# A change to a kernel

A Trainium2 kernel in Tile for eight cores. Each change is traced through the code before it is run; then its result is given, and at the end why.

## The reference

~~~python
import numpy as np
import jax
import jax.numpy as jnp
def _softmax(x, axis=-1):
    return jax.nn.softmax(x, axis=axis)
def _gelu(x):
    return jax.nn.gelu(x, approximate=True)
def _silu(x):
    return jax.nn.silu(x)
def _sigmoid(x):
    return jax.nn.sigmoid(x)
def _layernorm(x, axis=-1, eps=1e-05):
    m = jnp.mean(x, axis=axis, keepdims=True)
    v = jnp.var(x, axis=axis, keepdims=True)
    return (x - m) / jnp.sqrt(v + eps)
def _scatter_add(tgt, idx, src, axis=0):
    return tgt.at[idx].add(src)
def _segment_sum(src, seg, n):
    return jax.ops.segment_sum(src, seg, n)
kernel_name = 'mk_flamingo_gated_d1_seqx_r4_a3a7af'
def setup_float32(seed: int=0):
    np.random.seed(seed)
    _w = jnp.asarray
    def _rec_inputs():
        import jax
        import jax.numpy as jnp
        _rk = jax.random.key(0)
        x = 2.818e-05 + 1 * jax.random.normal(jax.random.fold_in(_rk, 1), (16, 256, 256), jnp.float32)
        _lenS = 256 - jax.random.randint(jax.random.fold_in(_rk, 7), (16,), 0, max(1, 256 // 4) + 1, jnp.int32)
        _lenS2 = 256 - jax.random.randint(jax.random.fold_in(_rk, 8), (16,), 0, max(1, 256 // 4) + 1, jnp.int32)
        _ctx_1024P = jax.random.normal(jax.random.fold_in(_rk, 11), (16, 16, 256), jnp.float32)
        _ctx_1024c = jax.random.dirichlet(jax.random.fold_in(_rk, 511), 0.3 * jnp.ones((16,), jnp.float32), (16, 256))
        _ctx_1024t = jnp.einsum('bsk,bkd->bsd', _ctx_1024c, _ctx_1024P)
        _ctx_1024t = _ctx_1024t * jax.lax.rsqrt(jnp.mean(jnp.square(_ctx_1024t)) + 1e-12) * 0.953939
        ctx_1024 = 7.22013e-05 + 1.00017 * (_ctx_1024t + 0.3 * jax.random.normal(jax.random.fold_in(_rk, 611), (16, 256, 256), jnp.float32))
        _g = jax.random.normal(jax.random.fold_in(_rk, 9001), (2, 1), jnp.float32)
        _g = jnp.sign(_g) * jnp.maximum(jnp.abs(_g), 1.0) + (_g == 0) * 1.0
        g_xattn = _g[0]
        g_ffn = _g[1]
        return (x, ctx_1024, g_xattn, g_ffn)
    x, ctx_1024, g_xattn, g_ffn = _rec_inputs()
    def _L0_xattn_setup():
        import jax, jax.numpy as jnp
        import numpy as np
        INPUT_SIZE = 256
        HIDDEN_SIZE = 256
        key = jax.random.key(0)
        kq, kc, k1, k2, k3 = jax.random.split(key, 5)
        B, LQ, LC = (8, 256, 512)
        q = jax.random.normal(kq, (B, LQ, INPUT_SIZE), dtype=jnp.float32)
        c = jax.random.normal(kc, (B, LC, INPUT_SIZE), dtype=jnp.float32)
        s = 1.0 / np.sqrt(INPUT_SIZE)
        wq = jax.random.normal(k1, (INPUT_SIZE, HIDDEN_SIZE), dtype=jnp.float32) * s
        wk = jax.random.normal(k2, (INPUT_SIZE, HIDDEN_SIZE), dtype=jnp.float32) * s
        wv = jax.random.normal(k3, (INPUT_SIZE, HIDDEN_SIZE), dtype=jnp.float32) * s
        return {'q': q, 'c': c, 'wq': wq, 'wk': wk, 'wv': wv}
    _L0_xattn_all = _L0_xattn_setup()
    _L0_xattn_in = {k: v for k, v in _L0_xattn_all.items() if k in ('wq', 'wk', 'wv')}
    del _L0_xattn_all
    def _L0_ffn_setup():
        import jax, jax.numpy as jnp
        import numpy as np
        TOP_K = 2
        key = jax.random.key(0)
        ks = jax.random.split(key, 5)
        B, S, D, H, E = (2, 512, 256, 704, 8)
        x = jax.random.normal(ks[0], (B, S, D), dtype=jnp.float32)
        Wg = jax.random.normal(ks[1], (E, D), dtype=jnp.float32) * 0.02
        W1 = jax.random.normal(ks[2], (E, H, D), dtype=jnp.float32) * 0.02
        W2 = jax.random.normal(ks[3], (E, H, D), dtype=jnp.float32) * 0.02
        W3 = jax.random.normal(ks[4], (E, D, H), dtype=jnp.float32) * 0.02
        return {'x': x, 'Wg': Wg, 'W1': W1, 'W2': W2, 'W3': W3}
    _L0_ffn_all = _L0_ffn_setup()
    _L0_ffn_in = {k: v for k, v in _L0_ffn_all.items() if k in ('Wg', 'W1', 'W2', 'W3')}
    del _L0_ffn_all
    return {'x': x, 'ctx_1024': ctx_1024, 'g_xattn': g_xattn, 'g_ffn': g_ffn, 'L0_xattn_wq': _L0_xattn_in['wq'], 'L0_xattn_wk': _L0_xattn_in['wk'], 'L0_xattn_wv': _L0_xattn_in['wv'], 'L0_ffn_Wg': _L0_ffn_in['Wg'], 'L0_ffn_W1': _L0_ffn_in['W1'], 'L0_ffn_W2': _L0_ffn_in['W2'], 'L0_ffn_W3': _L0_ffn_in['W3']}
def reference_float32(x, ctx_1024, g_xattn, g_ffn, L0_xattn_wq, L0_xattn_wk, L0_xattn_wv, L0_ffn_Wg, L0_ffn_W1, L0_ffn_W2, L0_ffn_W3):
    import jax
    import jax.numpy as jnp
    def _L0_xattn_ref(q, c, wq, wk, wv):
        import jax, jax.numpy as jnp
        import numpy as np
        INPUT_SIZE = 256
        HIDDEN_SIZE = 256
        Q = jnp.einsum('bld,dh->blh', c, wq)
        K = jnp.einsum('bld,dh->blh', q, wk)
        V = jnp.einsum('bld,dh->blh', q, wv)
        attn = jnp.einsum('bch,bqh->bcq', Q, K)
        attn = jax.nn.softmax(attn, axis=2)
        out = jnp.einsum('bcq,bqh->bch', attn, V)
        return out
    def _L0_ffn_ref(x, Wg, W1, W2, W3):
        import jax, jax.numpy as jnp
        import numpy as np
        TOP_K = 2
        B, S, D = x.shape
        E = Wg.shape[0]
        xt = x.reshape(B * S, D)
        scores = xt @ Wg.T
        topk_scores, topk_idx = jax.lax.top_k(scores, TOP_K)
        gate = jax.nn.silu(jnp.einsum('td,ehd->teh', xt, W1))
        up = jnp.einsum('td,ehd->teh', xt, W2)
        y = jnp.einsum('teh,edh->ted', gate * up, W3)
        onehot = jax.nn.one_hot(topk_idx, E, dtype=x.dtype)
        w = jnp.einsum('tke,tk->te', onehot, topk_scores)
        out = jnp.einsum('te,ted->td', w, y)
        return out.reshape(B, S, D)
    x = x + jnp.tanh(g_xattn[0]) * _L0_xattn_ref(ctx_1024, _layernorm(x, axis=-1), L0_xattn_wq, L0_xattn_wk, L0_xattn_wv)
    x = x + jnp.tanh(g_ffn[0]) * _L0_ffn_ref(_layernorm(x, axis=-1), L0_ffn_Wg, L0_ffn_W1, L0_ffn_W2, L0_ffn_W3)
    return x
_drawn_inputs = setup_float32
def setup_float32(seed=0):
    import zlib
    import numpy as np
    out = dict(_drawn_inputs(seed))
    spreads = {}
    factors = {'L0_ffn_Wg': 5.229, 'L0_ffn_W1': 4.704, 'L0_ffn_W2': 4.632, 'L0_ffn_W3': 4.647}
    for name, (base, spread) in spreads.items():
        noise = np.random.default_rng([zlib.crc32(name.encode()), seed]).standard_normal(out[name].shape)
        drawn = base * np.exp(spread * noise) if base else spread * noise
        out[name] = jnp.asarray(drawn.astype(out[name].dtype))
    for name, factor in factors.items():
        out[name] = (out[name] * factor).astype(out[name].dtype)
    return out
def setup_inputs():
    return {k: jnp.asarray(v).astype(jnp.bfloat16) for k, v in setup_float32(0).items()}
def reference(**inputs):
    out = reference_float32(**{k: v.astype(jnp.float32) for k, v in inputs.items()})
    return jax.tree.map(lambda v: v.astype(jnp.bfloat16), out)
~~~

## The kernel

This version passes the check below.

~~~python
import concourse.bass as bass
from concourse import mybir
from concourse.dve_ops import TENSOR_MUL_SAT
from concourse.libnrt import ArmIdentity, fabric_of
F32 = mybir.dt.float32
BF = mybir.dt.bfloat16
FH = mybir.dt.float16
I32 = mybir.dt.int32
U32 = mybir.dt.uint32
AF = mybir.ActivationFunctionType
ALU = mybir.AluOpType
AX = mybir.AxisListType
ET = mybir.EngineType
GROUPS = [list(range(8))]
BIG = 3.0e38
def input_shard_spec():
    ax = ("core_a", "core_b", "hbm")
    return {
        "x": (ax, None, None),
        "ctx_1024": (ax, None, None),
        "L0_ffn_W1": (ax, None, None),
        "L0_ffn_W2": (ax, None, None),
        "L0_ffn_W3": (ax, None, None),
    }
def chip_arms():
    arms = {}
    for k in range(128):
        a = ArmIdentity(k, n=128)
        arms[a.logical] = a
    return arms
def kernel(tc, ins, outs):
    nc = tc.nc
    x_d, c_d = ins["x"], ins["ctx_1024"]
    w1_d, w2_d, w3_d = ins["L0_ffn_W1"], ins["L0_ffn_W2"], ins["L0_ffn_W3"]
    out_d = outs[0]
    V, A, G, T, SP = nc.vector, nc.scalar, nc.gpsimd, nc.tensor, nc.sync
    arms, fab = chip_arms(), fabric_of(None)
    def root_of(arm):
        t = arms[arm.logical - arm.logical % 8].pa
        return t, fab.reachable_engines(arm.pa.rid, arm.pa.se_id, t.rid, t.se_id)
    with tc.sbuf_pool(name="sb", bufs=1) as sb, tc.psum_pool(name="ps", bufs=1) as pp:
        def tl(name, shape, dt, **kw):
            return sb.tile(shape, dt, name=name, **kw)
        bank = [pp.tile([128, 512], F32, name=f"bank{i}") for i in range(8)]
        def bv(i, dt=F32):
            return bank[i][:] if dt == F32 else bank[i][:].bitcast(dt)
        ring = [0, 6]
        def nxt():
            i = ring[0] % ring[1]
            ring[0] += 1
            return i
        with tc.manual_schedule(engines={ET.PE, ET.Activation, ET.DVE, ET.Pool}):
            wc = tl("wc", [128, 11, 256], BF)
            w3 = tl("w3", [128, 2, 704], BF, tag="r0")
            gx = tl("gx", [128, 2], BF)
            wg = tl("wg", [8, 256], BF)
            def warm(n, i):
                for _ in range(n):
                    T.matmul(bv(i), lhsT=zz[:, 0:128], rhs=zz[:], start=True, stop=True)
            wqk = tl("wqk", [128, 3, 2, 256], BF, tag="r2")
            xb = tl("xb", [128, 2, 2, 256], BF)
            cb = tl("cb", [128, 2, 2, 256], BF)
            SP.dma_start(out=wc[:, 1:6, :], in_=w1_d[0, 0:640, :].rearrange("(p j) d -> p j d", j=5))
            A.dma_start(out=wg[:], in_=ins["L0_ffn_Wg"][:, :])
            A.dma_start(out=wc[:, 6:11, :], in_=w2_d[0, 0:640, :].rearrange("(p j) d -> p j d", j=5))
            SP.dma_start(out=wc[0:64, 0, :], in_=w1_d[0, 640:704, :])
            A.dma_start(out=wc[64:128, 0, :], in_=w2_d[0, 640:704, :])
            for i, nm in ((1, "L0_xattn_wk"), (0, "L0_xattn_wq")):
                (SP, A)[i].dma_start(out=wqk[:, i, :, :], in_=ins[nm][:, :].rearrange("(t p) h -> p t h", p=128))
            SP.dma_start(out=cb[:].rearrange("p b j d -> p b (j d)"), in_=c_d[:, :, :].rearrange("b (p j) d -> p b (j d)", j=2))
            A.dma_start(out=xb[:].rearrange("p b j d -> p b (j d)"), in_=x_d[:, :, :].rearrange("b (p j) d -> p b (j d)", j=2))
            SP.dma_start(out=wqk[:, 2, :, :], in_=ins["L0_xattn_wv"][:, :].rearrange("(t p) h -> p t h", p=128))
            SP.dma_start(out=w3[:], in_=w3_d[0, :, :].rearrange("(t p) h -> p t h", p=128))
            cs, xs = [cb[:, b] for b in range(2)], [xb[:, b] for b in range(2)]
            idb = tl("idb", [128, 128], BF)
            idh = tl("idh", [128, 128], FH)
            ones = tl("ones", [128, 128], BF)
            tri = tl("tri", [128, 128], BF)
            io256 = tl("io256", [128, 256], BF)
            io512 = tl("io512", [128, 512], FH)
            io8 = tl("io8", [128, 8], F32)
            iof = tl("iof", [128, 512], F32, tag="q1")
            zz = tl("zz", [128, 512], BF)
            mh = tl("mh", [128, 4], F32)
            z8 = tl("z8", [128, 8], F32)
            ci = tl("ci", [128, 4], I32)
            wT = tl("wT", [128, 22, 128], BF)
            w3T = tl("w3T", [128, 6, 2, 128], BF)
            WT1 = tl("WT1", [128, 8, 1280], BF)
            WT2 = tl("WT2", [128, 8, 1536], BF)
            W3 = tl("W3", [128, 8, 1536], BF)
            ev = tl("ev", [128, 8, 2, 2, 256], BF)
            V.memset(zz[:], 0.0)
            V.memset(mh[:], -0.5)
            V.memset(z8[:], 0.0)
            for i, v in enumerate((1, 2, 256, 272)):
                V.memset(ci[:, i:i + 1], v)
            G.memset(ones[:], 1.0)
            G.affine_select(out=idb[:], in_=ones[:], compare_op=ALU.is_equal, fill=0.0, base=0,
                            pattern=[[1, 128]], channel_multiplier=-1)
            G.memset(w3T[64:128, 5, :, :], 0.0)
            G.dma_start(out=gx[:, 0:1], in_=ins["g_xattn"][:].unsqueeze(0).broadcast_to([128, 1]))
            G.dma_start(out=gx[:, 1:2], in_=ins["g_ffn"][:].unsqueeze(0).broadcast_to([128, 1]))
            G.tensor_copy(out=idh[:], in_=idb[:])
            G.affine_select(out=tri[:], in_=ones[:], compare_op=ALU.is_ge, fill=0.0, base=0,
                            pattern=[[1, 128]], channel_multiplier=-1)
            for i in range(8):
                T.matmul(bv(i), lhsT=zz[:, 0:128], rhs=zz[:], start=True, stop=True)
            def w_tr(blocks, eng, o0):
                p = bv(nxt(), BF)
                for i, (t, j) in enumerate(blocks):
                    T.transpose(p[:, i * 128:(i + 1) * 128], wc[:, j, t * 128:(t + 1) * 128], idb[:])
                n = len(blocks)
                eng(out=wT[:, o0:o0 + n, :].rearrange("p j q -> p (j q)"), in_=p[:, 0:n * 128])
            gs = tl("gs", [8, 1], F32)
            wgc = tl("wgc", [8, 256], F32)
            wgh = tl("wgh", [8, 2, 256], BF)
            wgT = tl("wgT", [128, 2, 2, 8], BF)
            V.tensor_reduce(out=gs[:], in_=wg[:], axis=AX.X, op=ALU.add)
            V.tensor_scalar(out=gs[:], in0=gs[:], scalar1=-1.0 / 256, scalar2=None, op0=ALU.mult)
            V.tensor_scalar(out=wgc[:], in0=wg[:], scalar1=gs[:], scalar2=None, op0=ALU.add)
            V.tensor_copy(out=wgh[:, 0, :], in_=wgc[:])
            V.tensor_tensor(out=wgh[:, 1, :], in0=wgc[:], in1=wgh[:, 0, :], op=ALU.subtract)
            th = tl("th", [128, 2], F32)
            A.activation(out=th[:], in_=gx[:], func=AF.Tanh)
            wcoll = tc.collective(replica_groups=GROUPS, shared_outs=[WT1[:], WT2[:], W3[:]], sems=3, stream="w")
            wcc = wcoll.__enter__()
            w_tr([(0, j) for j in range(1, 6)], V.tensor_copy, 0)
            w_tr([(1, j) for j in range(1, 6)], V.tensor_copy, 5)
            winc1 = wcc.remote_dma_broadcast_einops(
                WT1[:], wT[:, 0:10, :].rearrange("p j q -> p (j q)"), remote_sem=wcc.sems[0], repeat="R p f -> S p R f")
            w_tr([(0, j) for j in range(6, 11)], A.copy, 12)
            w_tr([(1, j) for j in range(6, 11)], V.tensor_copy, 17)
            w_tr([(0, 0), (1, 0)], A.copy, 10)
            winc2 = wcc.remote_dma_broadcast_einops(
                WT2[:], wT[:, 10:22, :].rearrange("p j q -> p (j q)"), remote_sem=wcc.sems[1], repeat="R p f -> S p R f")
            G.memset(ev[:].rearrange("p a b c d -> p (a b c d)").bitcast(F32), 0.0)
            G.iota(iof[:], pattern=[[1, 512]], base=1, channel_multiplier=0,
                   allow_small_or_imprecise_dtypes=True)
            G.tensor_scalar(out=io8[:], in0=iof[:, 0:8], scalar1=-1.0, scalar2=None, op0=ALU.add)
            G.tensor_copy(out=io256[:], in_=iof[:, 0:256])
            G.tensor_copy(out=io512[:], in_=iof[:])
            ig = 6
            for hl in range(2):
                for dt in range(2):
                    T.transpose(bv(ig, BF)[:, (hl * 2 + dt) * 8:(hl * 2 + dt) * 8 + 8], wgh[:, hl, dt * 128:(dt + 1) * 128], idb[0:8, 0:8])
            wqkT = tl("wqkT", [128, 3, 2, 256], BF, tag="r1")
            iqk, iv = nxt(), nxt()
            for i in (1, 0, 2):
                p = bv(iqk, BF)[:, i * 512:(i + 1) * 512] if i < 2 else bv(iv, BF)[:, 0:512]
                for ht in range(2):
                    for dt in range(2):
                        T.transpose(p[:, ht * 256 + dt * 128: ht * 256 + dt * 128 + 128],
                                    wqk[:, i, dt, ht * 128:(ht + 1) * 128], idb[:])
            V.tensor_copy(out=wqkT[:, 0:2, :, :].rearrange("p i a b -> p (i a b)"), in_=bv(iqk, BF))
            A.copy(out=wqkT[:, 2, :, :].rearrange("p a b -> p (a b)"), in_=bv(iv, BF)[:, 0:512])
            cx = [tl(f"cx{b}", [128, 2, 2, 2, 128], BF) for b in range(2)]
            def tr_cx(b):
                p = bv(nxt(), BF)
                for w, src in enumerate((cs[b], xs[b])):
                    for dt in range(2):
                        for j in range(2):
                            o = ((w * 2 + dt) * 2 + j) * 128
                            T.transpose(p[:, o:o + 128], src[:, j, dt * 128:(dt + 1) * 128], idb[:])
                return p
            warm(3, 7)
            pm = [bv(nxt())[:, 0:256] for _ in range(2)]
            for m in range(2):
                for k in range(2):
                    T.matmul(pm[m], lhsT=wqkT[:, 1, k, m * 128:(m + 1) * 128], rhs=wqkT[:, 0, k, :], start=k == 0, stop=k == 1)
            p0 = tr_cx(0)
            p1 = tr_cx(1)
            warm(4, 7)
            st = tl("st", [128, 4, 6], F32)
            mv = tl("mv", [128, 4, 2], F32)
            rs = tl("rs", [128, 4], F32)
            V.tensor_copy(out=wgT[:].rearrange("p a b c -> p (a b c)"), in_=bv(ig, BF)[:, 0:32])
            for q in range(4):
                V.bn_stats(out=st[:, q, :], in_=xs[q // 2][:, q % 2, :])
            ms = tl("ms", [128, 2], F32)
            Mh = tl("Mh", [128, 2, 2, 256], BF, tag="q0")
            for m in range(2):
                V.tensor_reduce(out=ms[:, m:m + 1], in_=pm[m], axis=AX.X, op=ALU.add)
            V.tensor_scalar(out=ms[:], in0=ms[:], scalar1=-1.0 / 256, scalar2=None, op0=ALU.mult)
            for m in range(2):
                A.activation(out=Mh[:, 0, m, :], in_=pm[m], func=AF.Identity, bias=ms[:, m:m + 1])
            V.tensor_copy(out=cx[0][:].rearrange("p w t j q -> p (w t j q)"), in_=p0)
            for m in range(2):
                V.scalar_tensor_tensor(out=Mh[:, 1, m, :], in0=pm[m], scalar=ms[:, m:m + 1],
                                       in1=Mh[:, 0, m, :], op0=ALU.add, op1=ALU.subtract)
            A.copy(out=cx[1][:].rearrange("p w t j q -> p (w t j q)"), in_=p1)
            wu = tl("wu", [128, 2, 16], BF)
            pu = bv(7)
            for m in range(2):
                n = 0
                for k in range(2):
                    for hl in range(2):
                        T.matmul(pu[:, m * 8:m * 8 + 8], lhsT=wqkT[:, 2, k, m * 128:(m + 1) * 128], rhs=wgT[:, hl, k, :],
                                 start=n == 0, stop=n == 3)
                        n += 1
            for q in range(4):
                V.bn_aggr(out=mv[:, q, :], in_=st[:, q, :])
            V.tensor_scalar(out=rs[:], in0=mv[:, :, 1], scalar1=1e-5, scalar2=None, op0=ALU.add)
            G.tensor_tensor(out=rs[:], in0=rs[:], in1=mh[:], op=ALU.pow)
            V.tensor_copy(out=wu[:, 0, :], in_=pu[:, 0:16])
            V.tensor_tensor(out=wu[:, 1, :], in0=pu[:, 0:16], in1=wu[:, 0, :], op=ALU.subtract)
            GW = [tl(f"GW{b}", [128, 2, 2, 256], BF) for b in range(2)]
            vv = [tl(f"vv{b}", [128, 2, 256], FH) for b in range(2)]
            pGv = []
            for b in range(2):
                pG = bv(nxt())
                for m in range(2):
                    n = 0
                    for hl in range(2):
                        for k in range(2):
                            T.matmul(pG[:, m * 256:(m + 1) * 256], lhsT=Mh[:, hl, k, m * 128:(m + 1) * 128],
                                     rhs=cx[b][:, 0, k, :, :].rearrange("p j q -> p (j q)"), start=n == 0, stop=n == 3)
                            n += 1
                pGv.append(pG.rearrange("p (m d) -> p m d", m=2))
                A.copy(out=GW[b][:, 0, :, :], in_=pGv[b])
            def gw_lo(b, eng):
                eng.tensor_tensor(out=GW[b][:, 1, :, :], in0=pGv[b], in1=GW[b][:, 0, :, :], op=ALU.subtract)
            gw_lo(0, V)
            vw = [tl(f"vw{b}", [128, 2, 2, 8], FH) for b in range(2)]
            for b in range(2):
                ps = bv(6 + b)
                for j in range(2):
                    n = 0
                    for k in range(2):
                        for hl in range(2):
                            T.matmul(ps[:, j * 8:j * 8 + 8], lhsT=cx[b][:, 0, k, j, :], rhs=wu[:, hl, k * 8:k * 8 + 8], start=n == 0, stop=n == 3)
                            n += 1
            Pt = [tl(f"P{b}", [128, 2, 256], FH) for b in range(2)]
            nb = [tl(f"nb{b}", [128, 2], F32) for b in range(2)]
            sm = [tl(f"sm{b}", [128, 2], F32) for b in range(2)]
            def logits(b):
                pl = [bv(nxt())[:, 0:256] for _ in range(2)]
                for hl in range(2):
                    for j in range(2):
                        for k in range(2):
                            T.matmul(pl[j], lhsT=cx[b][:, 1, k, j, :], rhs=GW[b][:, hl, k, :], start=hl + k == 0, stop=hl + k == 2)
                return pl
            def softmax(b, pl, *js):
                for j in js:
                    V.tensor_reduce(out=nb[b][:, j:j + 1], in_=pl[j], axis=AX.X, op=ALU.max)
                    V.scalar_tensor_tensor(out=nb[b][:, j:j + 1], in0=nb[b][:, j:j + 1], scalar=-1.0,
                                           in1=rs[:, b * 2 + j:b * 2 + j + 1], op0=ALU.mult, op1=ALU.mult)
                    A.activation(out=Pt[b][:, j, :], in_=pl[j], func=AF.Exp, bias=nb[b][:, j:j + 1],
                                 scale=rs[:, b * 2 + j:b * 2 + j + 1], accum_out=sm[b][:, j:j + 1])
            def w3_tr():
                p, q = bv(nxt(), BF), bv(4, BF)
                for j in (4, 5, 0, 1, 2, 3):
                    for dt in range(2):
                        o = (j * 2 + dt) * 128
                        if j < 4:
                            T.transpose(p[:, o:o + 128], w3[:, dt, 0:640].rearrange("p (q j) -> p j q", j=5)[:, j, :], idb[:])
                        elif j == 4:
                            T.transpose(q[:, o - 1024:o - 896], w3[:, dt, 0:640].rearrange("p (q j) -> p j q", j=5)[:, j, :], idb[:])
                        else:
                            T.transpose(q[0:64, o - 1024:o - 896], w3[:, dt, 640:704], idb[:])
                return p, q
            def vw_evac(b):
                ps = bv(6 + b)
                V.tensor_copy(out=vw[b][:, 0, :, :].rearrange("p j e -> p (j e)"), in_=ps[:, 0:16])
                V.tensor_tensor(out=vw[b][:, 1, :, :].rearrange("p j e -> p (j e)"), in0=ps[:, 0:16],
                                in1=vw[b][:, 0, :, :].rearrange("p j e -> p (j e)"), op=ALU.subtract)
            vw_evac(0)
            vw_evac(1)
            pl0 = logits(0)
            softmax(0, pl0, 0)
            softmax(0, pl0, 1)
            gw_lo(1, V)
            for b in range(2):
                pv = bv(nxt())
                for j in range(2):
                    for k in range(2):
                        T.matmul(pv[:, j * 256:(j + 1) * 256], lhsT=cx[b][:, 0, k, j, :], rhs=wqk[:, 2, k, :], start=k == 0, stop=k == 1)
                A.copy(out=vv[b][:].rearrange("p j d -> p (j d)"), in_=pv)
            pl1 = logits(1)
            def w3_send():
                wi = wcc.remote_dma_broadcast_einops(
                    W3[:], w3T[:].rearrange("p j t q -> p (j t q)"), remote_sem=wcc.sems[2], repeat="R p f -> S p R f")
                wcc.wait_inc(wcc.sems[0], winc1, acquire=[WT1[:]])
                wcc.wait_inc(wcc.sems[1], winc2, acquire=[WT2[:]])
                wcc.wait_inc(wcc.sems[2], wi, acquire=[W3[:]])
                wcoll.__exit__(None, None, None)
            PT = [tl(f"PT{b}", [128, 2, 2, 128], FH) for b in range(2)]
            x1 = [tl(f"x1_{b}", [128, 2, 256], F32) for b in range(2)]
            xtb = [tl(f"xtb{b}", [128, 2, 256], BF) for b in range(2)]
            S = [tl(f"S{b}", [128, 2, 8, 256], BF) for b in range(2)]
            rank = [tl(f"rank{b}", [128, 24], F32) for b in range(2)]
            oh = [tl(f"oh{b}", [128, 2, 2, 8], BF) for b in range(2)]
            wts = [tl(f"wts{b}", [128, 2, 2], F32) for b in range(2)]
            po_ = [None, None]
            mx8 = [tl(f"mx8{b}", [128, 2, 8], F32) for b in range(2)]
            ix8 = [tl(f"ix8{b}", [128, 2, 8], U32) for b in range(2)]
            msk = [tl(f"msk{b}", [128, 2, 8], BF) for b in range(2)]
            posm = [tl(f"posm{b}", [128, 2, 8], F32) for b in range(2)]
            st2 = [tl(f"st2{b}", [128, 2, 6], F32) for b in range(2)]
            mv2 = [tl(f"mv2{b}", [128, 2, 2], F32) for b in range(2)]
            rs2 = [tl(f"rs2{b}", [128, 2], F32) for b in range(2)]
            nbm = [tl(f"nbm{b}", [128, 2], F32) for b in range(2)]
            nbi = [tl(f"nbi{b}", [128, 2, 8], I32) for b in range(2)]
            bas = [tl(f"bas{b}", [128, 8], F32) for b in range(2)]
            def st_scale(b, j):
                V.reciprocal(out=sm[b][:, j:j + 1], in_=sm[b][:, j:j + 1])
                V.tensor_scalar(out=Pt[b][:, j, :], in0=Pt[b][:, j, :], scalar1=sm[b][:, j:j + 1], scalar2=th[:, 0:1],
                                op0=ALU.mult, op1=ALU.mult)
            def st_tr(b):
                p = bv(nxt(), FH)[:, 0:512]
                for j in range(2):
                    for kt in range(2):
                        T.transpose(p[:, kt * 256 + j * 128: kt * 256 + j * 128 + 128], Pt[b][:, j, kt * 128:(kt + 1) * 128], idh[:])
                return p
            def st_pt(b, p):
                V.tensor_copy(out=PT[b][:].rearrange("p a b c -> p (a b c)"), in_=p)
            def st_pv(b):
                po = bv(nxt()).rearrange("p (j d) -> p j d", j=2)
                po_[b] = po
                ps = bv(6 + b)
                for j in range(2):
                    o = ps[:, 16 + j * 8:24 + j * 8]
                    n = 0
                    for k in range(2):
                        for hl in range(2):
                            T.matmul(o, lhsT=cx[b][:, 1, k, j, :], rhs=wgT[:, hl, k, :], start=n == 0, stop=False)
                            n += 1
                    for kt in range(2):
                        for hl in range(2):
                            n += 1
                            T.matmul(o, lhsT=PT[b][:, kt, j, :], rhs=vw[b][:, hl, kt, :], start=False, stop=n == 8)
                for j in range(2):
                    T.matmul(po[:, j, :], lhsT=idb[:], rhs=xs[b][:, j, :], start=True, stop=False)
                    for kt in range(2):
                        T.matmul(po[:, j, :], lhsT=PT[b][:, kt, j, :], rhs=vv[b][:, kt, :], start=False, stop=kt == 1)
            def st_top(b):
                ps = bv(6 + b)
                for j in range(2):
                    V.max(out=mx8[b][:, j, :], in_=ps[:, 16 + j * 8:24 + j * 8])
                for j in range(2):
                    V.max_index(out=ix8[b][:, j, :], in_max=mx8[b][:, j, :], in_values=ps[:, 16 + j * 8:24 + j * 8])
                V.tensor_tensor(out=oh[b][:], in0=io8[:].unsqueeze(1).unsqueeze(1).broadcast_to([128, 2, 2, 8]),
                                in1=ix8[b][:, :, 0:2].unsqueeze(3).broadcast_to([128, 2, 2, 8]), op=ALU.is_equal)
                V.tensor_tensor(out=msk[b][:], in0=oh[b][:, :, 0, :], in1=oh[b][:, :, 1, :], op=ALU.add)
                T.matmul(ps[:, 32:40], lhsT=tri[:], rhs=msk[b][:, 0, :], start=True, stop=True)
                T.matmul(ps[:, 40:48], lhsT=tri[:], rhs=msk[b][:, 1, :], start=True, stop=False)
                T.matmul(ps[:, 40:48], lhsT=ones[:], rhs=msk[b][:, 0, :], start=False, stop=True)
                for j in range(2):
                    T.matmul(ps[:, 48:56], lhsT=ones[:], rhs=msk[b][:, j, :], start=j == 0, stop=j == 1)
            def st_stat(b):
                for j in range(2):
                    V.bn_stats(out=st2[b][:, j, :], in_=po_[b][:, j, :])
                for j in range(2):
                    V.bn_aggr(out=mv2[b][:, j, :], in_=st2[b][:, j, :])
                V.tensor_scalar(out=rs2[b][:], in0=mv2[b][:, :, 1], scalar1=1e-5, scalar2=None, op0=ALU.add)
                G.tensor_tensor(out=rs2[b][:], in0=rs2[b][:], in1=mh[:, 0:2], op=ALU.pow)
            def st_pos(b):
                ps = bv(6 + b)
                V.tensor_tensor(out=posm[b][:], in0=ps[:, 32:48].rearrange("p (j e) -> p j e", j=2), in1=msk[b][:], op=ALU.mult)
                V.tensor_scalar(out=nbi[b][:, 0, :], in0=ps[:, 48:56], scalar1=1.0, scalar2=None, op0=ALU.max)
                A.copy(out=rank[b][:], in_=ps[:, 32:56])
            def st_xtb(b):
                V.scalar_tensor_tensor(out=nbm[b][:], in0=mv2[b][:, :, 0], scalar=-1.0, in1=rs2[b][:], op0=ALU.mult, op1=ALU.mult)
                for j in range(2):
                    A.activation(out=xtb[b][:, j, :], in_=po_[b][:, j, :], func=AF.Identity, bias=nbm[b][:, j:j + 1], scale=rs2[b][:, j:j + 1])
                A.copy(out=x1[b][:], in_=po_[b])
            def st_bas(b):
                cnt = rank[b][:, 16:24]
                V.tensor_tensor_scan(out=bas[b][:], data0=cnt, data1=z8[:], initial=0.0, op0=ALU.add, op1=ALU.add)
                V.tensor_tensor(out=bas[b][:], in0=bas[b][:], in1=cnt, op=ALU.subtract)
                V.tensor_copy(out=nbi[b][:, 1, :], in_=bas[b][:])
                V.scalar_tensor_tensor(out=wts[b][:], in0=mx8[b][:, :, 0:2], scalar=th[:, 1:2],
                                       in1=rs2[b][:].unsqueeze(2).broadcast_to([128, 2, 2]), op0=ALU.mult, op1=ALU.mult)
            def st_S(b, eng, es):
                for e in es:
                    for j in range(2):
                        eng.tensor_scalar(out=S[b][:, j, e, :], in0=io256[:], scalar1=posm[b][:, j, e:e + 1], scalar2=None, op0=ALU.is_equal)
            why = "a group has 256 tokens and 512 pairs"
            _, cr = nc.values_load_multi_w_load_instructions(
                ci[0:1, 0:4], engines=(ET.PE, ET.Activation, ET.DVE), min_val=1, max_val=272, skip_runtime_bounds_check_because=why)
            c1, c2, c256, c272 = cr
            def load_regs(b, row, engines, lo, hi):
                r = []
                for i in range(2):
                    _, q = nc.values_load_multi_w_load_instructions(
                        nbi[b][0:1, row, i * 4:i * 4 + 4], engines=engines, min_val=lo, max_val=hi, skip_runtime_bounds_check_because=why)
                    r += list(q)
                return r
            def set_shapes(b, en):
                n = load_regs(b, 0, (en.engine,), 1, 256)
                for i in (0, 4):
                    if en is T:
                        T.move_shape([T.shape_register(b * 8 + i + q) for q in range(4)],
                                     [[(c1, n[i + q]), (c1, c1), (c1, c1), (c1, c1)] for q in range(4)])
                    else:
                        en.move_shape([en.shape_register(b * 16 + i + q) for q in range(4)],
                                      [[(c1, n[i + q]), (c256, c2), (c1, c1), (c1, c1)] for q in range(4)])
                        en.move_shape([en.shape_register(b * 16 + 8 + i + q) for q in range(4)],
                                      [[(c1, n[i + q]), (c272, c2), (c1, c1), (c1, c1)] for q in range(4)])
            hs = [tl(f"h{e}", [128, 6, 272], BF, tag=f"r{e}") for e in range(8)]
            yT = [[tl(f"yT{b}_{dt}", [128, 768], BF) for dt in range(2)] for b in range(2)]
            Sw = [tl(f"Sw{b}", [128, 2, 512], BF) for b in range(2)]
            swT = [tl(f"swT{b}", [128, 4, 2, 128], BF, tag=f"q{b}") for b in range(2)]
            yv = [tl(f"yv{b}", [128, 4, 256], BF) for b in range(2)]
            pos = [tl(f"pos{b}", [128, 2, 2], F32) for b in range(2)]
            tmp = tl("tmp", [128, 2, 2, 8], F32)
            xgs = {}
            def gather(g, e, bk=None):
                Rn = T.shape_register(g * 8 + e)
                p = bv(nxt() if bk is None else bk).rearrange("p (t n) -> p t n", t=2)
                for dt in range(2):
                    for j in range(2):
                        T.matmul(p[:, dt, :].shape_from_register(Rn), lhsT=xtb[g][:, j, dt * 128:(dt + 1) * 128],
                                 rhs=S[g][:, j, e, :].shape_from_register(Rn), start=j == 0, stop=j == 1)
                xg = tl("xg", [128, 2, 256], BF, tag="xg", bufs=8)
                R = A.shape_register(g * 16 + e)
                A.activation(out=xg[:].shape_from_register(R), in_=p.shape_from_register(R), func=AF.Copy)
                xgs[g, e] = xg
            def ffn_a(g, e):
                Rn = T.shape_register(g * 8 + e)
                xg = xgs.pop((g, e))
                for pr in range(3):
                    pga = bv(nxt()).rearrange("p (q n) -> p q n", q=2)
                    pup = bv(nxt()).rearrange("p (q n) -> p q n", q=2)
                    for up in range(2):
                        for q in range(2):
                            i = pr * 2 + q
                            for k in range(2):
                                if i == 5:
                                    lw = WT2[:, e, k * 128 + 64 * up:k * 128 + 64 * up + 128]
                                elif up:
                                    lw = WT2[:, e, (2 + k * 5 + i) * 128:(3 + k * 5 + i) * 128]
                                else:
                                    lw = WT1[:, e, (k * 5 + i) * 128:(k * 5 + i + 1) * 128]
                                T.matmul((pup if up else pga)[:, q, :].shape_from_register(Rn), lhsT=lw,
                                         rhs=xg[:, k, :].shape_from_register(Rn), start=k == 0, stop=k == 1)
                    sl = tl("sl", [128, 2, 272], BF, tag="sl", bufs=4)
                    A.activation(out=sl[:, :, 0:256].shape_from_register(A.shape_register(g * 16 + 8 + e)),
                                 in_=pga.shape_from_register(A.shape_register(g * 16 + e)), func=AF.Silu)
                    R2 = V.shape_register(g * 16 + 8 + e)
                    V.custom_op(TENSOR_MUL_SAT, out=hs[e][:, pr * 2:pr * 2 + 2, 0:256].shape_from_register(R2),
                                in0=pup.shape_from_register(V.shape_register(g * 16 + e)),
                                in1=sl[:, :, 0:256].shape_from_register(R2), s0=BIG, s1=-BIG)
            def ffn_b(g, e0, ba, bd):
                pd = [bv(nxt()).rearrange("p (q n) -> p q n", q=2) for _ in range(2)]
                for q in range(2):
                    e = e0 + q
                    Rn = T.shape_register(g * 8 + e)
                    Wv = W3[:, e, :].rearrange("p (j t q) -> p j t q", t=2, q=128)
                    for dt in range(2):
                        for blk in range(6):
                            T.matmul(pd[dt][:, q, :].shape_from_register(Rn), lhsT=Wv[:, blk, dt, :],
                                     rhs=hs[e][:, blk, 0:256].shape_from_register(Rn), start=blk == 0, stop=blk == 5)
                for q in range(2):
                    A.copy(out=yT[g][0][:, bass.ds(ba[e0 + q], 256)], in_=pd[0][:, q, :])
                    V.tensor_copy(out=yT[g][1][:, bass.ds(bd[e0 + q], 256)], in_=pd[1][:, q, :])
            def sw_pos(g):
                t = rank[g][:, 0:16].rearrange("p (j e) -> p j e", j=2)
                V.tensor_tensor(out=t, in0=t, in1=bas[g][:].unsqueeze(1).broadcast_to([128, 2, 8]), op=ALU.add)
                V.tensor_tensor(out=tmp[:], in0=t.unsqueeze(2).broadcast_to([128, 2, 2, 8]), in1=oh[g][:], op=ALU.mult)
                V.tensor_reduce(out=pos[g][:], in_=tmp[:], axis=AX.X, op=ALU.add)
            def sw_build(g, j):
                s2 = tl("s2", [128, 512], BF, tag="s2", bufs=2)
                V.tensor_scalar(out=Sw[g][:, j, :], in0=io512[:], scalar1=pos[g][:, j, 0:1], scalar2=wts[g][:, j, 0:1],
                                op0=ALU.is_equal, op1=ALU.mult)
                V.tensor_scalar(out=s2[:], in0=io512[:], scalar1=pos[g][:, j, 1:2], scalar2=wts[g][:, j, 1:2],
                                op0=ALU.is_equal, op1=ALU.mult)
                G.tensor_tensor(out=Sw[g][:, j, :], in0=Sw[g][:, j, :], in1=s2[:], op=ALU.add)
            def sw_tr(g):
                p = bv(nxt(), BF)
                for s in range(4):
                    for j in range(2):
                        T.transpose(p[:, (s * 2 + j) * 128:(s * 2 + j + 1) * 128], Sw[g][:, j, s * 128:(s + 1) * 128], idb[:])
                A.copy(out=swT[g][:].rearrange("p a b c -> p (a b c)"), in_=p)
            def y_tr(g):
                for hf in range(2):
                    p = bv(nxt(), BF)[:, 0:512]
                    for s in range(2):
                        for dt in range(2):
                            T.transpose(p[:, (s * 2 + dt) * 128:(s * 2 + dt + 1) * 128],
                                        yT[g][dt][:, (hf * 2 + s) * 128:(hf * 2 + s + 1) * 128], idb[:])
                    (A.copy if hf == 0 else V.tensor_copy)(out=yv[g][:, hf * 2:hf * 2 + 2, :].rearrange("p a b -> p (a b)"), in_=p)
            def combine(g, j):
                po = bv(nxt())[:, 0:256]
                for s in range(4):
                    T.matmul(po, lhsT=swT[g][:, s, j, :], rhs=yv[g][:, s, :], start=s == 0, stop=s == 3)
                res = tl(f"res{g}_{j}", [128, 256], BF)
                V.tensor_tensor(out=res[:], in0=po, in1=x1[g][:, j, :], op=ALU.add)
                return res
            ov = out_d[:, :, :].rearrange("(r b) (p j) d -> b j p r d", b=2, j=2)
            def send(g, pieces):
                res = [combine(g, j) for j in range(2)]
                for arm in tc.SwitchCoreId([ET.Pool], n=128):
                    r = arm.logical % 8
                    t, m = root_of(arm)
                    for j, p0, p1, sem in pieces:
                        cc.remote_dma(ev[p0:p1, r, g, j, :], res[j][p0:p1, :], remote_sem=cc.sems[sem],
                                      pid=t.pnc, routing_id=t.rid, dma_engine_mask=m)
                    if r == 0:
                        tot = sum(bin(root_of(arms[arm.logical + q])[1]).count("1") for q in range(8))
                        for j, p0, p1, sem in pieces:
                            cc.wait_inc(cc.sems[sem], tot, acquire=[ev[p0:p1, :, g, j, :]])
                for j, p0, p1, sem in pieces:
                    SP.dma_start(out=ov[g, j][p0:p1], in_=ev[p0:p1, :, g, j, :])
            st_scale(0, 0)
            st_scale(0, 1)
            pa = st_tr(0)
            wpa, wpb = w3_tr()
            st_pt(0, pa)
            softmax(1, pl1, 0)
            softmax(1, pl1, 1)
            A.copy(out=w3T[:, 4, :, :].rearrange("p t q -> p (t q)"), in_=wpb[:, 0:256])
            A.copy(out=w3T[0:64, 5, :, :].rearrange("p t q -> p (t q)"), in_=wpb[0:64, 256:512])
            dum = tl("dum", [128, 2], F32)
            A.activation(out=dum[:], in_=th[:], func=AF.Silu)
            st_pv(0)
            st_top(0)
            st_stat(0)
            st_pos(0)
            st_S(0, V, (0,))
            st_S(0, G, (6, 7))
            st_scale(1, 0)
            st_scale(1, 1)
            ring[0] = 1
            pb = st_tr(1)
            ring[0] = 5
            st_xtb(0)
            A.copy(out=w3T[:, 0:4, :, :].rearrange("p j t q -> p (j t q)"), in_=wpa)
            w3_send()
            st_S(0, V, (1,))
            st_pt(1, pb)
            st_S(0, V, (2,))
            st_pv(1)
            set_shapes(0, T)
            set_shapes(0, A)
            gather(0, 0, 0)
            gather(0, 1, 2)
            st_S(0, V, (3,))
            st_top(1)
            gather(0, 2, 4)
            st_stat(1)
            st_S(0, V, (4,))
            st_pos(1)
            gather(0, 3, 1)
            st_S(0, V, (5,))
            st_xtb(1)
            set_shapes(0, V)
            st_S(1, G, range(0, 5))
            ring[:] = [0, 8]
            with tc.collective(replica_groups=GROUPS, shared_outs=[ev[:]], sems=5, stream="o") as cc:
                for e in range(8):
                    ffn_a(0, e)
                    if e < 4:
                        gather(0, e + 4)
                    if e == 0:
                        st_bas(0)
                        sw_pos(0)
                    if e == 2:
                        sw_build(0, 0)
                    if e == 3:
                        for en in (T, A, V):
                            set_shapes(1, en)
                        ba = load_regs(0, 1, (ET.Activation,), 0, 512)
                        bd = load_regs(0, 1, (ET.DVE,), 0, 512)
                    if e == 4:
                        st_bas(1)
                        sw_pos(1)
                        gather(1, 0)
                    if e == 6:
                        gather(1, 1)
                ffn_b(0, 0, ba, bd)
                sw_build(0, 1)
                ffn_b(0, 2, ba, bd)
                gather(1, 2)
                ffn_b(0, 4, ba, bd)
                gather(1, 3)
                ffn_b(0, 6, ba, bd)
                st_S(1, G, range(5, 8))
                gather(1, 4)
                ffn_a(1, 0)
                sw_tr(0)
                ffn_a(1, 1)
                y_tr(0)
                ffn_a(1, 2)
                gather(1, 5)
                send(0, ((0, 0, 128, 0), (1, 0, 128, 1)))
                ffn_a(1, 3)
                gather(1, 6)
                ffn_a(1, 4)
                gather(1, 7)
                sw_build(1, 0)
                ffn_a(1, 5)
                sw_build(1, 1)
                ffn_a(1, 6)
                ba = load_regs(1, 1, (ET.Activation,), 0, 512)
                bd = load_regs(1, 1, (ET.DVE,), 0, 512)
                ffn_a(1, 7)
                ffn_b(1, 0, ba, bd)
                ffn_b(1, 2, ba, bd)
                sw_tr(1)
                ffn_b(1, 4, ba, bd)
                ffn_b(1, 6, ba, bd)
                y_tr(1)
                send(1, ((0, 0, 128, 2), (1, 0, 64, 3), (1, 64, 128, 4)))
~~~

## The check

Each version is built for the chip and then run in the instruction-level simulator with its race detector on. The run must end, and the outputs must be finite and agree with the reference within bounds. A version can fail by a data race, a semaphore race, a deadlock, NaN or inf, wrong values, a read of memory that it has not written, or a refusal by the build. The simulator fills memory that was never written with NaN and refuses most reads of bytes that still belong to an earlier tile. Tile gives a tile its slot at its first write; tiles of one tag take their slots in the order in which the code first writes them, while other ready work may be reordered; a deadlock over slots is found when the kernel is built.

## Change 1, to the kernel above

~~~diff
--- before.py
+++ after.py
@@ -45,7 +45,10 @@
         def bv(i, dt=F32):
             return bank[i][:] if dt == F32 else bank[i][:].bitcast(dt)
         ring = [0, 6]
+        queue = []
         def nxt():
+            if queue:
+                return queue.pop(0)
             i = ring[0] % ring[1]
             ring[0] += 1
             return i
@@ -175,7 +178,7 @@
             mv = tl("mv", [128, 4, 2], F32)
             rs = tl("rs", [128, 4], F32)
             V.tensor_copy(out=wgT[:].rearrange("p a b c -> p (a b c)"), in_=bv(ig, BF)[:, 0:32])
-            for q in range(4):
+            for q in range(1):
                 V.bn_stats(out=st[:, q, :], in_=xs[q // 2][:, q % 2, :])
             ms = tl("ms", [128, 2], F32)
             Mh = tl("Mh", [128, 2, 2, 256], BF, tag="q0")
@@ -198,6 +201,8 @@
                         T.matmul(pu[:, m * 8:m * 8 + 8], lhsT=wqkT[:, 2, k, m * 128:(m + 1) * 128], rhs=wgT[:, hl, k, :],
                                  start=n == 0, stop=n == 3)
                         n += 1
+            for q in range(1, 4):
+                V.bn_stats(out=st[:, q, :], in_=xs[q // 2][:, q % 2, :])
             for q in range(4):
                 V.bn_aggr(out=mv[:, q, :], in_=st[:, q, :])
             V.tensor_scalar(out=rs[:], in0=mv[:, :, 1], scalar1=1e-5, scalar2=None, op0=ALU.add)
@@ -264,18 +269,24 @@
                 V.tensor_copy(out=vw[b][:, 0, :, :].rearrange("p j e -> p (j e)"), in_=ps[:, 0:16])
                 V.tensor_tensor(out=vw[b][:, 1, :, :].rearrange("p j e -> p (j e)"), in0=ps[:, 0:16],
                                 in1=vw[b][:, 0, :, :].rearrange("p j e -> p (j e)"), op=ALU.subtract)
+            pl0 = logits(0)
+            softmax(0, pl0, 0)
+            gw_lo(1, V)
+            softmax(0, pl0, 1)
             vw_evac(0)
             vw_evac(1)
-            pl0 = logits(0)
-            softmax(0, pl0, 0)
-            softmax(0, pl0, 1)
-            gw_lo(1, V)
             for b in range(2):
                 pv = bv(nxt())
                 for j in range(2):
                     for k in range(2):
                         T.matmul(pv[:, j * 256:(j + 1) * 256], lhsT=cx[b][:, 0, k, j, :], rhs=wqk[:, 2, k, :], start=k == 0, stop=k == 1)
                 A.copy(out=vv[b][:].rearrange("p j d -> p (j d)"), in_=pv)
+            ring[0] = 2
+            wpa, wpb = w3_tr()
+            A.copy(out=w3T[:, 0:4, :, :].rearrange("p j t q -> p (j t q)"), in_=wpa)
+            A.copy(out=w3T[:, 4, :, :].rearrange("p t q -> p (t q)"), in_=wpb[:, 0:256])
+            A.copy(out=w3T[0:64, 5, :, :].rearrange("p t q -> p (t q)"), in_=wpb[0:64, 256:512])
+            ring[0] = 5
             pl1 = logits(1)
             def w3_send():
                 wi = wcc.remote_dma_broadcast_einops(
@@ -342,6 +353,8 @@
                 V.tensor_tensor(out=oh[b][:], in0=io8[:].unsqueeze(1).unsqueeze(1).broadcast_to([128, 2, 2, 8]),
                                 in1=ix8[b][:, :, 0:2].unsqueeze(3).broadcast_to([128, 2, 2, 8]), op=ALU.is_equal)
                 V.tensor_tensor(out=msk[b][:], in0=oh[b][:, :, 0, :], in1=oh[b][:, :, 1, :], op=ALU.add)
+            def st_rank(b):
+                ps = bv(6 + b)
                 T.matmul(ps[:, 32:40], lhsT=tri[:], rhs=msk[b][:, 0, :], start=True, stop=True)
                 T.matmul(ps[:, 40:48], lhsT=tri[:], rhs=msk[b][:, 1, :], start=True, stop=False)
                 T.matmul(ps[:, 40:48], lhsT=ones[:], rhs=msk[b][:, 0, :], start=False, stop=True)
@@ -359,10 +372,12 @@
                 V.tensor_tensor(out=posm[b][:], in0=ps[:, 32:48].rearrange("p (j e) -> p j e", j=2), in1=msk[b][:], op=ALU.mult)
                 V.tensor_scalar(out=nbi[b][:, 0, :], in0=ps[:, 48:56], scalar1=1.0, scalar2=None, op0=ALU.max)
                 A.copy(out=rank[b][:], in_=ps[:, 32:56])
+            def st_nbm(b):
+                V.scalar_tensor_tensor(out=nbm[b][:], in0=mv2[b][:, :, 0], scalar=-1.0, in1=rs2[b][:], op0=ALU.mult, op1=ALU.mult)
             def st_xtb(b):
-                V.scalar_tensor_tensor(out=nbm[b][:], in0=mv2[b][:, :, 0], scalar=-1.0, in1=rs2[b][:], op0=ALU.mult, op1=ALU.mult)
                 for j in range(2):
                     A.activation(out=xtb[b][:, j, :], in_=po_[b][:, j, :], func=AF.Identity, bias=nbm[b][:, j:j + 1], scale=rs2[b][:, j:j + 1])
+            def st_x1(b):
                 A.copy(out=x1[b][:], in_=po_[b])
             def st_bas(b):
                 cnt = rank[b][:, 16:24]
@@ -504,70 +519,76 @@
                     SP.dma_start(out=ov[g, j][p0:p1], in_=ev[p0:p1, :, g, j, :])
             st_scale(0, 0)
             st_scale(0, 1)
+            ring[0] = 1
             pa = st_tr(0)
-            wpa, wpb = w3_tr()
             st_pt(0, pa)
             softmax(1, pl1, 0)
             softmax(1, pl1, 1)
-            A.copy(out=w3T[:, 4, :, :].rearrange("p t q -> p (t q)"), in_=wpb[:, 0:256])
-            A.copy(out=w3T[0:64, 5, :, :].rearrange("p t q -> p (t q)"), in_=wpb[0:64, 256:512])
+            w3_send()
             dum = tl("dum", [128, 2], F32)
             A.activation(out=dum[:], in_=th[:], func=AF.Silu)
+            ring[0] = 3
             st_pv(0)
             st_top(0)
+            st_rank(0)
             st_stat(0)
             st_pos(0)
+            set_shapes(0, T)
             st_S(0, V, (0,))
-            st_S(0, G, (6, 7))
+            st_nbm(0)
+            set_shapes(0, A)
+            st_xtb(0)
+            st_S(0, G, (4, 5))
             st_scale(1, 0)
             st_scale(1, 1)
             ring[0] = 1
             pb = st_tr(1)
-            ring[0] = 5
-            st_xtb(0)
-            A.copy(out=w3T[:, 0:4, :, :].rearrange("p j t q -> p (j t q)"), in_=wpa)
-            w3_send()
             st_S(0, V, (1,))
             st_pt(1, pb)
-            st_S(0, V, (2,))
-            st_pv(1)
-            set_shapes(0, T)
-            set_shapes(0, A)
             gather(0, 0, 0)
             gather(0, 1, 2)
+            st_S(0, V, (2,))
+            ring[0] = 5
+            st_pv(1)
+            gather(0, 2, 4)
             st_S(0, V, (3,))
+            gather(0, 3, 1)
+            st_x1(0)
             st_top(1)
-            gather(0, 2, 4)
-            st_stat(1)
-            st_S(0, V, (4,))
-            st_pos(1)
-            gather(0, 3, 1)
-            st_S(0, V, (5,))
-            st_xtb(1)
             set_shapes(0, V)
-            st_S(1, G, range(0, 5))
-            ring[:] = [0, 8]
+            st_rank(1)
+            ring[:] = [5, 8]
+            queue[:] = [0, 3, 2, 6, 4, 1, 7]
             with tc.collective(replica_groups=GROUPS, shared_outs=[ev[:]], sems=5, stream="o") as cc:
                 for e in range(8):
                     ffn_a(0, e)
                     if e < 4:
                         gather(0, e + 4)
                     if e == 0:
+                        st_stat(1)
+                        st_pos(1)
+                        st_S(0, G, (6, 7))
+                        st_S(1, G, range(0, 5))
+                        st_nbm(1)
+                        st_xtb(1)
+                    if e == 1:
+                        st_x1(1)
+                    if e == 3:
                         st_bas(0)
-                        sw_pos(0)
-                    if e == 2:
-                        sw_build(0, 0)
-                    if e == 3:
                         for en in (T, A, V):
                             set_shapes(1, en)
                         ba = load_regs(0, 1, (ET.Activation,), 0, 512)
                         bd = load_regs(0, 1, (ET.DVE,), 0, 512)
                     if e == 4:
+                        gather(1, 0)
+                    if e == 5:
+                        sw_pos(0)
+                        sw_build(0, 0)
+                    if e == 6:
+                        gather(1, 1)
+                    if e == 7:
                         st_bas(1)
                         sw_pos(1)
-                        gather(1, 0)
-                    if e == 6:
-                        gather(1, 1)
                 ffn_b(0, 0, ba, bd)
                 sw_build(0, 1)
                 ffn_b(0, 2, ba, bd)
~~~

### Trace

**Step 1. Hunks in order.**
- `queue` is added; `nxt()` pops it before using the ring.
- `bn_stats` is split: q=0 early, q=1..3 after the `pu` matmuls (`st`, DVE).
- `logits(0)`, `softmax(0)` and `gw_lo(1)` move ahead of `vw_evac` (banks 0, 1, 2, 6, 7).
- `w3_tr` and its three copies move ahead of `logits(1)`, with `ring[0]` set to 2, then 5 (banks 2 and 4, `w3T`).
- `st_top` loses its four rank matmuls to `st_rank` (banks 6 and 7, columns 32:56).
- `st_xtb` splits into `st_nbm`, `st_xtb`, `st_x1` (`nbm`, `xtb`, `x1`, `po_`).
- The main sequence is reordered. `ring[:] = [5, 8]` and `queue[:] = [0, 3, 2, 6, 4, 1, 7]`. `st_stat(1)`, `st_pos(1)`, `st_xtb(1)`, `st_x1(1)` go inside the loop over `e`; `st_bas`, `sw_pos` and `sw_build` shift.

**Step 2. Is all of `st` written before `bn_aggr`?** q=0 is written early, q=1,2,3 by `for q in range(1, 4)` directly above the `bn_aggr` loop, on the same engine and the same tile. The four slots are covered, and `rs` precedes its first use in `softmax(0, pl0, 0)`.

**Step 3. Ring before the queue is set.** `w_tr` takes 0..4, `iqk`=5, `iv`=0, `pm`=1,2, `p0`=3, `p1`=4, `pG`=5,0. Then `logits(0)` takes 1,2 and the `pv` loop 3,4. `ring[0] = 2` gives `wpa` bank 2, and `wpb` is fixed at 4. Does this destroy live logits? Bank 2 holds `pl0[1]`, last read by `softmax(0, pl0, 1)`, printed earlier. Bank 4 holds `pv` of b=1, read by the `A.copy` into `vv[1]`, also earlier. `ring[0] = 5` gives `pl1` banks 5 and 0: `pG` 0 was read by `gw_lo(0, V)`, `pG` 1 by `gw_lo(1, V)`, now above it. Dependencies are tracked from tile accesses, so each overwrite waits for these readers.

**Step 4. `vw_evac` later.** It reads columns 0:16 of banks 6 and 7. Does anything write those banks in between? The next writer is `st_pv(0)` in bank 6 at columns 16:32, well after both evacuations. Its operand `vw[0]` is written by then.

**Step 5. `w3T` before the send.** Blocks 0..3 come from `wpa`, block 4 and rows 0:64 of block 5 from `wpb`, rows 64:128 of block 5 from the `G.memset`. All precede the new place of `w3_send()`. The transposes target bf16 views with even, aligned runs, which the PSUM page of the Trainium skill lists as landing at their own addresses.

**Step 6. Main sequence up to the queue.** `pa` takes bank 1. `st_pv(0)` after `ring[0] = 3` puts `po_[0]` in bank 3. `pb` takes bank 1, after `st_pt(0)`. `gather(0,0,0)` uses bank 0, free once `softmax(1, pl1, 1)` is done; `gather(0,1,2)` uses bank 2. `ring[0] = 5` puts `po_[1]` in bank 5. `gather(0,2,4)` and `gather(0,3,1)` follow the copies of `wpb` and `pb`. `st_x1(0)` reads bank 3 before the loop. Group 1's `ps` is `bv(6 + 1)`, bank 7, and `st_rank(1)` writes its columns 32:56.

**Step 7. `S[0]` and the shapes.** V builds e=0..3, G builds 4,5, then 6,7 at trip e=0. `gather(0, 4)` at e=0 reads S 4; `gather(0, 6)` is at e=2, after G's build. `set_shapes(0, T)` and `(0, A)` follow `st_pos(0)`, which writes `nbi[0]` row 0. `st_bas(0)` precedes the `load_regs(0, 1, ...)` at e=3. These orders hold.

**Step 8. First loop trip, popping by hand.** `ffn_a(0, 0)` has three `pr`, each calling `nxt()` twice: pr 0 takes 0,3; pr 1 takes 2,6; pr 2 takes 4,1. Bank 6 is safe, since `rank[0]`, `posm[0]` and `nbi[0]` were read out by `st_pos(0)`; the others were evacuated. Six entries are gone. Next comes `gather(0, e + 4)`, i.e. `gather(0, 4)` with `bk=None`, so it pops the seventh entry: bank 7.

Does bank 7 still hold something needed? After that gather the same trip runs `st_stat(1)` and `st_pos(1)`. The latter reads `ps[:, 32:48]` into `posm[1]`, `ps[:, 48:56]` into `nbi[1]`, and `ps[:, 32:56]` into `rank[1]`, all of bank 7. No earlier read of those columns is printed. The gather writes `p[:, 0, 0:n]` and `p[:, 1, 0:n]`, that is columns 0:n and 256:256+n, with n the token count of expert 4 in group 0. 512 pairs over eight experts average 64, so 32:56 is normally covered.

The order is fixed by the code, so dependency tracking preserves exactly this wrong order: the rank matmuls, then the gather, then `st_pos(1)`. The ranks and counts of group 1 become normalised token features of a few units, of either sign.

**Step 9. Second trip.** The queue is empty and `ring` is `[5, 8]`. `ffn_a(0, 1)` takes 5, 6, 7, 0, 1, 2. Its first `pga` writes bank 5, which is `po_[1]`. `st_xtb(1)` read it at e=0, but `st_x1(1)` is called at `if e == 1`, after `ffn_a(0, 1)`. So `x1[1]` also copies FFN pre-activations instead of the residual. This second loss is independent of n reaching column 56.

**Step 10. Consequence of Step 8.** `nbi[1][0:1, 0, :]` is partition 0 of bad counts, clamped below by 1, so shapes of about 1 to 5. `rank[1][:, 16:24]` feeds `st_bas(1)`, whose exclusive prefix sums give bases near zero, possibly negative, in place of 0..512. `ffn_b(1, ...)` writes `yT[1][dt][:, bass.ds(ba[...], 256)]`. With bases of a few units it covers roughly columns 0..265 and no further. `y_tr(1)` transposes `(hf * 2 + s) * 128` up to column 512. `yT1_*` has its own tag, so columns from about 266 to 511 are never written and hold NaN. `combine(1, j)` multiplies `yv` by `swT`; zero times NaN is NaN, and it enters `po` and `res`.

A negative base could instead put a dynamic slice outside `yT`. What the simulator does with a register below its declared minimum, with bounds checks skipped, is not shown.

**Step 11. Remaining places.** At the last trip e=7, `st_bas(1)` and `sw_pos(1)` precede `load_regs(1, 1, ...)` and `sw_build(1, 0)`. `sw_pos(0)` at e=5 precedes `sw_build(0, 0)`. `st_nbm(1)` follows `st_stat(1)`. No new semaphore wait appears, the engines listed in `manual_schedule` keep program order, and Tile adds the waits from the tracked tile accesses, so neither a race nor a deadlock is indicated.

**Step 12. Weighing.** Two live banks are overwritten before their last reader, on every schedule. Bank 7 comes first, corrupting counts and bases; bank 5 then corrupts the residual. The second alone would give finite wrong values. The first leaves much of `yT[1]` unwritten, so NaN should reach the output of group 1. An out-of-bounds slice from a negative base, or finite wrong values where expert 4 has few tokens, are the alternatives. The forecast is failure, by NaN.

Verdict before the run: it produces NaN or inf (chance of passing: 3 in 100).

### Result

The version produced NaN or inf.

~~~text
concourse.bass_interp.WorkerFailure: Worker process crashed during simulation: 1 (exit code 1), 3 (exit code 1), 7 (exit code 1)
Worker 1 raised bass_rust.NonfiniteError: bank1_101 has 64256 nan elements, 98.046875%
(The other workers' errors are in this exception's `raised`, and on stderr.)
~~~

## Trying a fix

Steps 8 and 10 found it. `bank1_101` fits `y_tr(1)`'s second `p`, bank 1 by ring count: 64256 is 251 of 256 slots times 256 features, so columns 261 to 511 were unwritten. The queue must spare bank 7 until `st_pos(1)` and, by Step 9, bank 5 until `st_x1(1)`.

~~~diff
--- before.py
+++ after.py
@@ -559,5 +559,5 @@
             st_rank(1)
             ring[:] = [5, 8]
-            queue[:] = [0, 3, 2, 6, 4, 1, 7]
+            queue[:] = [0, 3, 2, 6, 4, 1, 0, 3, 2, 6, 4, 1, 7, 0]
             with tc.collective(replica_groups=GROUPS, shared_outs=[ev[:]], sems=5, stream="o") as cc:
                 for e in range(8):
~~~

The fourteen entries serve exactly `ffn_a(0, 0)`, `gather(0, 4)`, `ffn_a(0, 1)` and `gather(0, 5)`. Bank 7 is next written after `st_pos(1)`, and bank 5 only at trip 2, after `st_x1(1)`. Bank 0 is evacuated before each reuse. Later ring picks shift by seven, but every helper evacuates its banks before returning. What remains is a fault that the NaN hid, such as a stale read or a detector report; the moved calls show none. Chance of passing: 88 in 100.

The patched version passed the check.

The run confirms that the fourteen-entry queue passes; it was not run on a chip. The patch cures the fault: `st_pos(1)` and `st_x1(1)` read banks 7 and 5 before these are reused, and the change keeps its order of calls. It gives `gather(0, 4)` bank 0, which must wait for the first `Silu` read in the same trip. Sparing bank 7 and sparing bank 5 were not tested apart, and the message bears on the first loss only.

## Why change 1 failed

The rule comes from the code: a bank's last reader must be issued before its next writer, because tracked dependencies keep a wrong order too. Before the change, `st_pos(1)` and the copy into `x1[1]` both preceded the loop, which protected banks 7 and 5. On a chip the same order would corrupt group 1's counts, offsets and output, so harm follows from the code, though no chip run shows it.

The trace in hindsight. Step 8 decided it, and Step 10 carried it to unwritten `yT[1]` columns. Step 1 is false in "its four rank matmuls": `st_rank` issues five, because the last statement runs twice. For worker 1 the NaN of Step 10 was reported, most likely at the copy in `y_tr(1)` and so ahead of `combine`. The message does not show whether any base was negative, so Step 10's doubt about such a register stays open. Step 9's second fault is real by the code but not shown by the message.

To carry over. When a change hands out PSUM banks in a new order or moves their readers, list the picks by hand and check that each bank's last reader is issued before its next writer, including, where there is a queue, single picks such as `gather(0, 4)` and the ring picks that follow the queue.
